# A change to a kernel

A Trainium2 kernel in raw Bass. Each change is traced through the code before it is run; then its result is given, and at the end why.

## The inputs

From the reference program:

~~~python
kernel_name = 'mk_decoder_preln_d1_seqx_r2_f2cef7'
~~~

The reference program's inputs, by name, type and shape:

~~~text
x: float32 [8, 224, 512]
ctx_1024: float32 [8, 750, 512]
mask_1x1xSxS2_fk0: float32 [1, 1, 224, 750]
L0_attn_qkv_w: float32 [1536, 512]
L0_attn_proj_w: float32 [512, 512]
L0_attn_proj_b: float32 [512]
L0_attn_curvature: float32 [1, 4, 1, 1]
L0_xattn_Wq: float32 [512, 512]
L0_xattn_bq: float32 [512]
L0_xattn_Wk: float32 [512, 512]
L0_xattn_bk: float32 [512]
L0_xattn_Wv: float32 [512, 512]
L0_xattn_bv: float32 [512]
L0_xattn_Wo: float32 [512, 512]
L0_xattn_bo: float32 [512]
L0_ffn_w_q: float32 [512, 2048]
L0_ffn_bn_gamma: float32 [2048]
L0_ffn_bn_beta: float32 [2048]
L0_ffn_keys: float32 [8, 128, 2, 128]
L0_ffn_down_embed: float32 [16384, 512]
L0_ffn_up_embed: float32 [16384, 512]
~~~

## The kernel

This version passes the check below. Parts that the changes do not touch are left out, as marked.

~~~python
from contextlib import ExitStack
import concourse.bass as bass
from concourse import mybir
F32 = mybir.dt.float32
U32 = mybir.dt.uint32
ALU = mybir.AluOpType
ACT = mybir.ActivationFunctionType
AX_X = mybir.AxisListType.X
B, S, D = 8, 224, 512
SC = 750
H, HD = 16, 32
N_SDPA, N_HYP, N_COS = 6, 4, 6
N_DOT = N_SDPA + N_COS
HEADS = (*range(N_SDPA), *range(N_SDPA + N_HYP, H), *range(N_SDPA, N_SDPA + N_HYP))
P = 128
KC = D // P
TT = 112
NT = S // TT
CT, NC = 125, SC // 125
# ... lines 20 to 22 left out
HYW = TT + S
LN_EPS = 1e-5
NEG = -3.0e38
SQRT_HD = float(HD) ** 0.5
def spread(ap, axis, n):
    ap = ap.unsqueeze(axis)
    shape = list(ap.shape)
    shape[axis] = n
    return ap.to_broadcast(shape)
class Steps:
    def __init__(self, sem, per):
        self.sem, self.per = sem, per
    def at(self, b, n):
        return b * self.per + n
def self_units():
    return ([(t, h) for t in range(NT) for h in range(N_DOT)]
            + [(t, h) for t in range(NT) for h in range(N_DOT, H)])
UNITS = self_units()
N_SDOT = NT * N_DOT
SELF_QUADS = [UNITS[u][:1] + (UNITS[u][1] // 4,) for u in range(0, NU, 4)]
NQ = NU // 4
TURNS = [0]
for turn_tile, _ in SELF_QUADS:
    TURNS.append(TURNS[-1] + turn_tile + 1)
QKV_ORDER = (0, 1, 3, 4, 2, 5)
N_NORM = N_COS + N_HYP
AHEAD_TILES = (B - 1) * S // P // 2 * 2
EDGE = (B - 1) * S - AHEAD_TILES * P
NRING, NLAST, NSELF = 6, 8, 12
ROOT_AT, LN_AT = 0, 4
RECIP_AT = {10: 0, 12: 1, 14: 2, 18: 4, 20: 3, 22: 5}
LAST_ROUND = N_SDOT // 4
FRONT_PE = {(0, 1): [("qkv_half", 0)], (0, 3): [("qkv_rest", 0), ("qkv", 1)], (1, 1): [("qkv", 2)], (2, 0): [("qkv", 3)],
            (3, 0): [("qkv", 4)], (3, 2): [("keys", 0)], (4, 0): [("qkv", 5)], (4, 2): [("keys", 1)], (5, 0): [("keys", 2)],
            (5, 1): [("turn_qk", 0)], (5, 2): [("turn_qk", 1)], (5, 3): [("turn_qk", 2)], (6, 0): [("keys", 3)],
            (6, 1): [("turn_qk", 3)], (6, 2): [("turn_qk", 4)], (6, 3): [("turn_qk", 5)], (7, 0): [("keys", 4)],
            (7, 3): [("keys", 5)]}
FRONT_DVE = {(1, 0): [("rotate", 0)], (1, 3): [("rotate", 1)], (1, 4): [("add_squares", 0), ("rotate", 2)],
             (2, 3): [("add_squares", 1), ("rotate", 3)], (2, 4): [("add_squares", 2)],
             (3, 3): [("add_squares", 3), ("close_sums", 0)], (4, 3): [("factors", 0)],
             (4, 4): [("scale_qk", 0), ("scale_qk", 1)], (5, 3): [("scale_qk", 2), ("scale_qk", 3)],
             (5, 4): [("keys_turned", 0)], (6, 4): [("keys_turned", 1)]}
FRONT_ACT = {(3, 0): ("values", 0), (3, 2): ("keys_out", 0), (4, 0): ("values", 1), (4, 2): ("keys_out", 1),
             (5, 0): ("keys_out", 2), (5, 1): ("turned", 0), (5, 3): ("turned", 2), (6, 0): ("keys_out", 3),
# ... lines 67 to 72 stand in the diff
            return ctx.enter_context(nc.sbuf_tensor(name, shape, dt))
        def sem(name):
            return ctx.enter_context(nc.semaphore(name))
        def steps(name, per):
            return Steps(sem(name), per)
        acc_flat = acc[:].rearrange("p n d -> p (n d)")
        xn_flat = xn_all[:].rearrange("p n d -> p (n d)")
        xt_flat = xn_t[:].rearrange("p c n -> p (c n)")
        w_qkv = acc_flat[:, 0:3 * KC * D].rearrange("p (c n) -> p c n", c=KC)
        x_in = acc_flat[0:TT, 3 * KC * D:3 * KC * D + NT * D].rearrange("p (t d) -> p t d", t=NT)
        w_proj, w_q, w_k = (xn_flat[:, i * KC * D:(i + 1) * KC * D].rearrange("p (c n) -> p c n", c=KC) for i in range(3))
        v_s = xn_flat[0:TT, 3 * KC * D:3 * KC * D + NT * D].rearrange("p (t d) -> p t d", t=NT)
        ctx_t = xt_flat[:, 0:KC * SC].rearrange("p (c n) -> p c n", c=KC)
        qk = xt_flat[0:TT, KC * SC:KC * SC + 2 * NT * (D + P)].rearrange("p (r n) -> p r n", r=2 * NT)
        rot_at = KC * SC + 2 * NT * (D + P)
        rot = xt_flat[0:TT, rot_at:rot_at + 3 * D].rearrange("p (i d) -> p i d", i=3)
        keys_t = w_in[:].rearrange("p (c n) -> p c n", c=KC + 1)
        w_v = sb("w_v", [P, KC, D])
        w_o = sb("w_o", [P, KC, D])
        proj_b = sb("proj_b", [P, D])
        bv = sb("bv", [P, D])
        bo = sb("bo", [P, D])
        bq = sb("bq", [P, KC])
        bk = sb("bk", [P, KC])
        rot_cos = sb("rot_cos", [TT, NT, HD])
        rot_sin = sb("rot_sin", [TT, NT, HD])
        curv = sb("curv", [P, N_HYP])
        mask = sb("mask", [TT, NT, SC])
        mask_bias = sb("mask_bias", [TT, NT, SC])
        ident = sb("ident", [P, P])
        causal = sb("causal", [TT, S])
        minus_half = sb("minus_half", [TT, NT])
        half = sb("half", [TT, 2 * NT * N_NORM])
        neg_curv = sb("neg_curv", [P, N_HYP])
        inv_curv = sb("inv_curv", [P, N_HYP])
        root_inv_curv = sb("root_inv_curv", [P, N_HYP])
        ones = sb("ones", [TT, 1])
        norm_add = sb("norm_add", [TT, N_NORM])
        factor = sb("factor", [TT, 2 * NT, H])
        k_t = sb("k_t", [P, KC, SC])
        v_c = sb("v_c", [CT, NC, D])
        x_b = sb("x_b", [TT, NT, D])
        x_n = sb("x_n", [TT, NT, D])
        act_t = sb("act_t", [P, KC, S])
# ... lines 117 to 127 left out
        x2_n = flat[:, 0:NT * D].rearrange("p (t d) -> p t d", t=NT)
# ... lines 129 to 132 left out
        squares = rot[:, 0:2, N_SDPA * HD:D]
# ... lines 134 to 141 left out
        x1 = sb("x1", [TT, NT, D])
# ... lines 143 to 204 left out
        v_done = steps("v_done", NC)
        v_ready = steps("v_ready", NC)
# ... lines 207 to 246 left out
        last = B - 1
# ... lines 248 to 270 left out
        def _(sp):
            def weight(dst, src, loaded):
                sp.dma_start(dst[:], src.rearrange("(c p) n -> p c n", p=P)).then_inc(loaded, 16)
            def next_inputs(b):
# ... lines 275 to 277 left out
                sp.wait_ge(v_done.sem, v_done.at(b, NC))
# ... lines 279 to 286 left out
            def experts_in():
# ... lines 288 to 300 left out
                for half in range(2):
                    first_w = a["ffn_wq"].rearrange("(c p) (f n) -> f p c n", p=P, n=P)[bass.ds(half * HF, 1)]
                    sp.dma_start(w_in[:, half * KC * P:(half + 1) * KC * P].rearrange("p (c n) -> p c n", c=KC),
                                 first_w.rearrange("o p c n -> (o p) c n")).then_inc(first_w_in, 16)
                for half in range(2):
                    first_k = a["keys_t"].rearrange("p (f n) -> f p n", n=NK)[bass.ds(half * HF, 1)]
# ... lines 307 to 316 left out
            for part in range(3):
                cols = slice(part * D, (part + 1) * D)
# ... lines 319 to 338 left out
        def _(pe):
# ... lines 340 to 346 left out
            def qkv(b, n, part=None):
# ... lines 348 to 359 left out
                for kc in {None: range(KC), 0: range(KC // 2), 1: range(KC // 2, KC)}[part]:
                    mm = nc.tensor.matmul(rows_bank(b, n)[0:TT, :], act_t[:, kc, t * TT:(t + 1) * TT],
                                          w_qkv[:, kc, third * D:(third + 1) * D],
# ... lines 363 to 389 left out
            def turn_qk(b, g):
# ... lines 391 to 401 left out
                for c in range(KC if r < 2 else 2):
                    src = qk[:, 2 * t + r, c * P:(c + 1) * P] if r < 2 else qk[:, 2 * t + c, D:D + P]
                    mm = nc.tensor.transpose(qk_bank(b, g)[:, c * TT:(c + 1) * TT], src, ident[0:TT, 0:TT])
                mm.then_inc(qk_tr.sem, 1)
            def front(b, q, place):
                if b is None:
                    return
                for stage, part in FRONT_PE.get((q, place), ()):
# ... lines 410 to 419 left out
            def hyp_scores(b, t):
# ... lines 421 to 423 left out
                for c in (KC - 1, KC):
                    for hh in range(N_HYP):
                        rows = head_rows_of(hh)
                        mm = nc.tensor.matmul(bank[hh][0:TT, 0:nk], q_s[rows, c, t * TT:(t + 1) * TT],
                                              keys_t[rows, c, 0:nk], start=(c == KC - 1), stop=(c == KC))
# ... lines 429 to 441 left out
            def values_group(b, j, prev, parts=range(KC)):
                if parts[0] == 0:
                    if j == 0:
                        pe.wait_ge(k_ready.sem, k_ready.at(b, 7))
                    elif j == 1 and prev is not None:
                        pe.wait_ge(x2_ready.sem, x2_ready.at(prev, NT))
                    else:
                        pe.wait_ge(v_ready.sem, v_ready.at(b, j))
                for kc in parts:
                    mm = nc.tensor.matmul(ps_y[0:CT, :], ctx_t[:, kc, j * CT:(j + 1) * CT], w_v[:, kc, :],
                                          start=(kc == 0), stop=(kc == KC - 1))
                if parts[-1] == KC - 1:
                    mm.then_inc(v_done.sem, 1)
# ... lines 455 to 463 left out
            def self_scores(b, s):
# ... lines 465 to 470 left out
                for i in range(4):
                    rows = head_rows_of(i)
                    mm = nc.tensor.matmul(bank[i][0:TT, 0:nk], q_s[rows, c, t * TT:(t + 1) * TT],
                                          keys_t[rows, c, 0:nk], start=True, stop=True)
# ... lines 475 to 492 left out
                else:
                    pe.wait_ge(k_ready.sem, k_ready.at(b, 2 * KC))
                for j in range(t + 1):
                    for i in range(4):
                        h = 4 * c + i
                        mm = nc.tensor.matmul(out_rows(i), v_s[:, j, h * HD:(h + 1) * HD],
                                              prob_s[:, s % 2, j, i, :], start=(j == 0), stop=(j == t))
                mm.then_inc(pv_done.sem, 1)
            def cross_scores(b, q, part):
                t, c = q % NT, q // NT
                if part == 1 or q >= 1:
                    pe.wait_ge(cs_masked.sem, cs_masked.at(b, 4 * q + 2 * part))
                for i in range(4):
                    rows = head_rows_of(i)
                    mm = nc.tensor.matmul(bank[i][0:TT, 0:HC], q_t[rows, c, t * TT:(t + 1) * TT],
                                          k_t[rows, c, part * HC:(part + 1) * HC], start=True, stop=True)
                mm.then_inc(cs_done.sem, 1)
            def cross_turn(b, u):
                pe.wait_ge(cp_ready.sem, cp_ready.at(b, u + 1))
                for i in range(2):
                    n = 2 * u + i
                    out = turn_bank[turn_place(n)]
                    if turn_place(n) == 2 and n % 8 == 2:
                        pe.wait_ge(co_ready.sem, co_ready.at(b, u // 4))
                    elif u >= 1:
                        pe.wait_ge(cpt_ready.sem, cpt_ready.at(b, turn_before(n) + 1))
                    for j in range(3):
                        o = (3 * i + j) * CT
                        mm = nc.tensor.transpose(out[0:CT, j * TT:(j + 1) * TT], cross_rows(b, u, 1)[:, 0, o:o + CT],
                                                 ident[0:TT, 0:TT])
                    mm.then_inc(cp_tr.sem, 1)
            def cross_weigh(b, q):
                if q >= 1:
                    pe.wait_ge(co_ready.sem, co_ready.at(b, q))
                else:
                    pe.wait_ge(so_ready.sem, so_ready.at(b, NQ))
                for j in range(NC):
                    if j % 3 == 0:
                        pe.wait_ge(cpt_ready.sem, cpt_ready.at(b, 8 * q + 6 + j // 3 + 1))
                    for i in range(4):
                        h = q // NT * 4 + i
                        mm = nc.tensor.matmul(out_rows(i), v_c[:, j, h * HD:(h + 1) * HD],
                                              prob_t[0:CT, i, j * TT:(j + 1) * TT], start=(j == 0),
                                              stop=(j == NC - 1))
# ... lines 537 to 544 stand in the diff
                    values_group(b, s - 2, prev)
                elif s == NC + 1:
                    keys_group(b, 7)
            def middle(b, prev):
                pe.wait_ge(q_turned.sem, q_turned.at(b, 2 * NT))
                pe.wait_ge(k_turned.sem, k_turned.at(b, NT))
                if prev is not None:
                    pe.wait_ge(k_ready.sem, k_ready.at(b, 6))
                    pe.wait_ge(cs_masked.sem, cs_masked.at(prev, NU))
                hyp_scores(b, 0)
                if prev is not None:
                    cross_weigh(prev, NQ - 2)
                else:
                    keys_group(b, START_KEYS + 1)
                hyp_scores(b, 1)
                if prev is not None:
                    for u in (NU - 4, NU - 3):
                        cross_turn(prev, u)
                else:
                    keys_group(b, START_KEYS + 2)
                self_scores(b, 0)
                keys_group(b, 6 if prev is not None else 7)
                if prev is not None:
                    for u in (NU - 2, NU - 1):
                        cross_turn(prev, u)
                    cross_weigh(prev, NQ - 1)
                self_scores(b, 1)
                values_group(b, 0, prev)
                if prev is not None:
                    spread_sums(prev, 1)
                for s in range(1, NQ + 2):
                    if 2 <= s < N_SDOT // 4:
                        self_scores(b, s)
                    fill(b, s, prev)
                    if 1 <= s <= NQ:
                        if s == 1 and prev is not None:
                            pe.wait_ge(act_ready.sem, act_ready.at(prev, 3 * NT))
                        self_turn(b, s - 1)
                    if s == NQ + 1:
                        spread_sums(b, 0)
                    if s >= 2:
                        self_weigh(b, s - 2, prev)
                for t in range(NT):
                    if t == 1:
# ... lines 589 to 592 left out
                values_group(b, NC - 1, prev, range(KC - 1))
# ... lines 594 to 599 left out
                values_group(b, NC - 1, prev, range(KC - 1, KC))
# ... lines 601 to 606 left out
            def turn_edge():
                pe.wait_ge(xn_edge_in, 16)
                pe.wait_ge(v_ready.sem, v_ready.at(last, NC))
# ... lines 610 to 695 left out
            def first_front():
                for n, j in enumerate(QKV_ORDER):
# ... lines 698 to 726 left out
        def _(dve):
# ... lines 728 to 773 left out
            def factors(b):
                dve.wait_ge(norms_ready.sem, norms_ready.at(b, 1))
                nc.vector.tensor_scalar(sums[:, :, 0:N_COS], norms[:, :, 0:N_COS], 1e-12, None, ALU.max)
                times = qk[:, :, D:].rearrange("p r (h d) -> p r h d", d=HD)
# ... lines 778 to 785 left out
            def scale_qk(b, r):
                view = qk[:, r, 0:D].rearrange("p (h d) -> p h d", h=H)
# ... lines 788 to 794 left out
            def front(b, q, place):
                if b is None:
                    return
                for stage, part in FRONT_DVE.get((q, place), ()):
# ... lines 799 to 813 left out
            def values_out(b, j):
                dve.wait_ge(v_done.sem, v_done.at(b, j + 1))
                nc.vector.tensor_tensor(v_c[:, j, :], ps_y[0:CT, :], bv[0:CT, :], ALU.add)\
                    .then_inc(v_ready.sem, 1)
# ... lines 818 to 832 left out
                                            spread_out(b, k, t)[:, 0:KC * TT].rearrange("p (c n) -> p c n", c=KC),
                                            ALU.mult)\
                        .then_inc(act_ready.sem, 1)
            def residual_2(b, t):
                if t == 0:
                    dve.wait_ge(x1b_ready.sem, x1b_ready.at(b, 1))
                dve.wait_ge(proj_done.sem, proj_done.at(b, NT + t + 1))
                nc.vector.tensor_tensor(x2[:, t, :], cross_bank(b, t)[0:TT, :], x_b[:, t, :], ALU.add)\
                    .then_inc(x2_ready.sem, 1)
            def output_stats(b, tiles=range(NT)):
                for t in tiles:
                    nc.vector.bn_stats(stats[:, t, :], x2[:, t, :])
                nc.vector.drain()
                for t in tiles:
                    nc.vector.bn_aggr(mean_var[:, t, :], stats[:, t, :])
                nc.vector.drain()
                cols = slice(tiles[0], tiles[-1] + 1)
                nc.vector.tensor_scalar(var_eps[:, cols], mean_var[:, cols, 1], LN_EPS, None, ALU.add)\
                    .then_inc(x2_var_ready.sem, 1)
            def output_normed(b, tiles=range(NT)):
                dve.wait_ge(x2_rstd_ready.sem, x2_rstd_ready.at(b, 1 + tiles[0]))
                for t in tiles:
                    nc.vector.tensor_scalar(x2_n[:, t, :], x2[:, t, :], mean_var[:, t, 0:1], rstd[:, t:t + 1],
                                            ALU.subtract, ALU.mult).then_inc(x2n_ready.sem, 1)
            def hyp_arg(b, g):
                t, hh = g // N_HYP, g % N_HYP
                nk = (t + 1) * TT
                dve.wait_ge(hyp_done.sem, hyp_done.at(b, t + 1))
                nc.vector.tensor_scalar(hyp_part(arg, t, hh), by_tile(bank[hh][0:TT, 0:nk]),
                                        neg_curv[0:TT, hh:hh + 1], 1.0 + 1e-7, ALU.mult, ALU.max)\
                    .then_inc(arg_ready.sem, 1)
            def shift(b, u):
                t, h = UNITS[u]
                nk = (t + 1) * TT
                if u < N_SDOT:
                    dve.wait_ge(s_done.sem, s_done.at(b, u // 4 + 1))
                    src = by_tile(bank[u % 4][0:TT, 0:nk])
                else:
                    src = hyp_part(hyp, t, h - N_DOT)
                if u >= NSELF:
                    dve.wait_ge(p_tr.sem, p_tr.at(b, TURNS[(u - NSELF) // 4 + 1]))
                dve.sem_inc(passed_dve, 1)
                nc.vector.tensor_tensor_reduce(by_tile(rows_s[:, u % NSELF, 0:nk]), src,
                                               by_tile(causal_of(t)), -1.0, 3.4e38,
# ... lines 877 to 884 stand in the diff
                    values_out(b, s - 2)
                if s == 3 and prev is not None:
                    output_stats(prev)
                if s == NC and prev is not None:
                    output_normed(prev)
            def middle(b, prev):
                if prev is not None:
                    shifted(prev, NU - 4)
                for g in range(N_HYP):
                    hyp_arg(b, g)
                if prev is not None:
                    shifted(prev, NU - 3)
                for g in range(N_HYP, N_HYP * NT):
                    hyp_arg(b, g)
                if prev is not None:
                    for u in (NU - 2, NU - 1):
                        shifted(prev, u)
                for u in range(4):
                    shift(b, u)
                dve.wait_ge(arg1_ready.sem, arg1_ready.at(b, 1))
                nc.vector.scalar_tensor_tensor(hyp, arg, -1.0, hyp, ALU.add, ALU.mult)\
                    .then_inc(hyp_sq_ready.sem, 1)
                if prev is not None:
                    inverses(prev, 1)
                for u in range(4, 8):
                    shift(b, u)
                values_out(b, 0)
                if prev is not None:
                    outputs(prev, 1)
                for s in range(1, NQ + 1):
                    for u in range(max(4 * s, 8), 4 * s + 4) if s < LAST_ROUND else range(4 * s, NU) if s == LAST_ROUND else ():
                        if u in RECIP_AT:
                            i = RECIP_AT[u]
                            if i == 0:
                                dve.wait_ge(hyp_scaled.sem, hyp_scaled.at(b, 1))
                            part = hyp[:, i // 2, (i % 2) * 2 * TT:(i % 2 + 1) * 2 * TT]
                            nc.vector.reciprocal(part, part)
                            nc.vector.drain()
                        shift(b, u)
                    fill(b, s, prev)
                inverses(b, 0)
                outputs(b, 0)
            def tail(b):
# ... lines 928 to 940 left out
                values_out(b, NC - 1)
# ... lines 942 to 1237 left out
        def _(pool):
# ... lines 1239 to 1261 left out
            def front(b):
                root(b, 0, slice(0, NT))
                for r in range(2 * NT):
                    pool.wait_ge(rot_parts.sem, rot_parts.at(b, r + 1))
                    nc.gpsimd.tensor_tensor(qk[:, r, 0:D], rot_a[:, r % 2, :], rot_b, ALU.add)\
                        .then_inc(rot_ready.sem, 1)
                    pool.wait_ge(rot_ready.sem, rot_ready.at(b, r + 1))
                    heads = qk[:, r, N_SDPA * HD:D]
# ... lines 1270 to 1304 left out
HF = 8
KD = 128
NK = 128
TOP = 8
NF = 2 * HF
TOK = B * S
NTF = TOK // P
# ... lines 1312 to 1315 left out
RING = 6
HU = TOP // 2
SPT = TOP // HU
NV = NTF * SPT
ND = TOP // HU
# ... lines 1321 to 1323 left out
PIECE_AT = {n0: i for i, (n0, n1) in enumerate(PIECES)}
def build_experts(nc, a, out, x2_dram, x2n_dram, acc, xn_all, xn_t, w_in, keys, gamma, beta, stats, ps_q, ps_m, ps_out, ident):
    with ExitStack() as ctx:
# ... lines 1327 to 1330 left out
        rows = sb("rows", [P, RING, HU, 2 * D])
# ... lines 1332 to 1338 left out
        q_t = sb("q_t", [P, TOK])
        best = sb("best", [P, 2, NTF, TOP])
        best_at = sb("best_at", [P, 2, NTF, TOP], U32)
        best_at_f = sb("best_at_f", [P, 2, NTF, TOP])
        top = sb("top", [P, NTF, TOP])
        at = sb("at", [P, NTF, TOP], U32)
        at_xy = sb("at_xy", [P, 2, PICK], U32)
        at_f = sb("at_f", [P, 2, PICK])
        chosen = sb("chosen", [P, 2, PICK])
        eight = sb("eight", [P, TOP])
        soft = sb("soft", [P, NTF, TOP])
        soft_sum = sb("soft_sum", [P, NTF])
        idx_next = sb("idx_next", [P, PICK], U32)
        gate_next = sb("gate_next", [P, PICK])
        idx = sb("idx", [P, PICK], U32)
        gate = sb("gate", [P, PICK])
        hidden = sb("hidden", [P, 2, HU])
        active = sb("active", [P, 2, HU])
        weight = sb("weight", [P, 2, HU])
        diag = sb("diag", [P, TOP, P])
        x2_in = sem("x2_in")
        ident_made = sem("ident_made")
        iota_ready = sem("iota_ready")
        w_loaded = [sem(f"w_loaded{s}") for s in range(2)]
        q_done = sem("q_done")
        bn_var = sem("bn_var")
        bn_std = sem("bn_std")
        affine_ready = sem("affine_ready")
        q_ready = sem("q_ready")
        sims_made = sem("sims_made")
        searched = sem("searched")
        soft_in = sem("soft_in")
        soft_out = sem("soft_out")
        idx_ready = sem("idx_ready")
        idx_here = sem("idx_here")
        rows_in = [sem(f"rows_in{g}") for g in range(RING)]
        rows_used = sem("rows_used")
        hidden_ready = sem("hidden_ready")
        active_ready = sem("active_ready")
        weight_ready = sem("weight_ready")
        diag_ready = sem("diag_ready")
        acc_done = sem("acc_done")
        out_stored = sem("out_stored")
        passed_dve = sem("passed_dve")
# ... lines 1383 to 1390 stand in the diff
            return ps_q[c]
        def sims_out(head, half, g):
            if head == 0 and half == 0:
                return ps_q[g // 2][:, (g % 2) * TPB * NK:(g % 2 + 1) * TPB * NK]
            return ps_m[g % 2][:, 0:TPB * NK]
        def sims_needed(head, half, g):
            if head == 0 and half == 0:
                return min(g // 2 * 2 + 2, NG)
            return NG * nth(head, half) + g + 1
        FIRST_SEARCHES = [(half, g) for n0, n1 in PIECES for half in range(2) for g in range(n0 // TPB, n1 // TPB)]
        def first_searched(half, g):
            return FIRST_SEARCHES.index((half, g)) + 1
        def piece_of(n0, n1):
            n = n1 - n0
            pair = q_t[:, 0:n * TOP * TOP].rearrange("p (t x y) -> p t x y", x=TOP, y=TOP)
            match = q_t[:, 0:2 * n * TOP * TOP].rearrange("p (s t k j) -> p s t k j", s=2, k=TOP, j=TOP)
            return pair, match
        def group(g):
            return range(g * TPB, min(NTF, (g + 1) * TPB))
        assert NTF % TPB == 0
        PE_STEPS = {k: [] for k in range(40)}
        DVE_STEPS = {k: [] for k in range(40)}
        for half, (p0, m0) in enumerate(((0, 12), (12, 23))):
            for i in range(2 * QC):
                PE_STEPS[p0 + i].append(("project", half, i))
            for c in range(QC):
                DVE_STEPS[p0 + 2 * c + 3].append(("count", half, c))
            DVE_STEPS[p0 + 10].append(("affine", half, 0))
            for g in range(NG):
                PE_STEPS[m0 + g].append(("match", half, g))
                DVE_STEPS[m0 + g + 2].append(("search", half, g))
        for k, part in ((32, 0), (33, 1), (34, 2), (35, 3)):
            DVE_STEPS[k].append(("pairs", 0, part))
        for k, part in ((36, 0), (36, 1), (37, 2), (38, 3), (39, 4)):
            DVE_STEPS[k].append(("choice", 0, part))
# ... lines 1426 to 1432 stand in the diff
                    2: [("search", 1, 3), ("search", 1, 4)], 3: [("search", 1, 5), ("search", 1, 6)],
                    4: [("pairs", 0, 0), ("pairs", 0, 1)], 5: [("pairs", 0, 2), ("pairs", 0, 3)],
                    6: [("choice", 0, 0), ("choice", 0, 1)], 7: [("choice", 0, 2), ("choice", 0, 3), ("choice", 0, 4)]}
        REST_ACT = {5: [("soften", 0, 0)]}
# ... lines 1437 to 1455 stand in the diff
            for h in range(HF):
                for v in range(NV):
                    def step():
                        for head, k in steps_in(h, v):
                            steps(head, k)
                    unit(h, v // SPT, v % SPT, step)
            finish()
        block = ctx.enter_context(nc.Block())
        @block.sync
        def _(sp):
            w_v = a["ffn_wq"].rearrange("(c p) (f n) -> f p c n", p=P, n=KD)
            k_v = a["keys_t"].rearrange("p (f n) -> f p n", n=NK)
            def block_in(head, half):
                f = head + half * HF
                src = w_v[bass.ds(f, 1)].rearrange("o p c n -> (o p) c n")
                sp.dma_start(w_q[:, half], src).then_inc(w_loaded[half], 16)
                src = k_v[bass.ds(f, 1)].rearrange("o p n -> (o p) n")
                sp.dma_start(keys[:, half], src).then_inc(w_loaded[half], 16)
            for dst, src in ((xn_all, x2n_dram), (acc, x2_dram)):
                sp.dma_start(dst[:, AHEAD_TILES:NTF, :], src.rearrange("(n p) d -> p n d", p=P)[:, AHEAD_TILES:NTF, :])\
                    .then_inc(x2_in, 16)
            for h in range(HF - 1):
                for half in range(2):
                    sp.wait_ge(sims_made, NG * nth(h, half) + NG)
                    block_in(h + 1, half)
            for t in range(NTF):
                sp.wait_ge(acc_done, NTF * (HF - 1) + t + 1 + 2)
                sp.dma_start(out.rearrange("b s d -> (b s) d")[t * P:(t + 1) * P, :], acc[:, t, :])\
                    .then_inc(out_stored, 16)
            sp.wait_ge(out_stored, 16 * NTF)
        @block.gpsimd
        def _(pool):
            nc.gpsimd.memset(ident[:], 0.0).then_inc(ident_made, 1)
            pool.wait_ge(ident_made, 1)
            nc.gpsimd.affine_select(out=ident[:], in_=ident[:], compare_op=ALU.not_equal, fill=1.0, base=0,
                                    pattern=[[-1, P]], channel_multiplier=1).then_inc(ident_made, 1)
            nc.gpsimd.iota(eight[:], [[1, TOP]], channel_multiplier=0, allow_small_or_imprecise_dtypes=True)\
                .then_inc(iota_ready, 1)
            table = a["experts"]
            for h in range(HF):
                for v in range(NV):
                    if h == 0 and v % SPT == 0 and v // SPT in PIECE_AT:
                        pool.wait_ge(idx_ready, PIECE_AT[v // SPT] + 1)
                        pool.sem_inc(passed_pool, 1)
                    if h >= 1 and v == 0:
                        pool.wait_ge(idx_ready, h + len(PIECES))
                        pool.sem_inc(passed_pool, 1)
                    if h >= 1 and v % (NV // 2) == 0:
# ... lines 1504 to 1518 stand in the diff
                n, c, part = nth(head, half), i // 2, i % 2
                if i == 0 and head >= 1:
                    pe.wait_ge(w_loaded[half], 32 * head)
                if part == 0:
                    if n == 2:
                        pe.wait_ge(searched, first_searched(0, min(2 * c + 1, NG - 1)))
                    elif n >= 3:
                        pe.wait_ge(q_ready, QC * (n - 1) + c + 1)
                for kc in (2 * part, 2 * part + 1):
                    mm = nc.tensor.matmul(q_bank(head, half, c)[:, 0:QN], w_q[:, half, kc, :], xn_t[:, kc, c * QN:(c + 1) * QN],
                                          start=(kc == 0), stop=(kc == KC - 1))
                if part == 1:
                    mm.then_inc(q_done, 1)
            def match_keys(head, half, g):
                n = nth(head, half)
                last_c = min(QC, -(-P * TPB * (g + 1) // QN))
                pe.wait_ge(q_ready, QC * n + (QC if n == 0 else max(2, last_c) if n == 1 else last_c))
                if n == 1 and g >= 2:
                    pe.wait_ge(searched, first_searched(1, g - 2))
                elif n >= 2:
                    pe.wait_ge(searched, NG * n + g - 1)
                for i in group(g):
                    mm = nc.tensor.matmul(sims_out(head, half, g)[:, (i % TPB) * NK:(i % TPB + 1) * NK],
                                          q_t[:, i * P:(i + 1) * P], keys[:, half, :], start=True, stop=True)
                mm.then_inc(sims_made, 1)
            def steps(head, k):
                for stage, half, part in steps_of(PE_STEPS, REST_PE, head, k):
# ... lines 1546 to 1557 stand in the diff
            def first_head():
                for i in range(2, 2 * QC):
                    project(0, 1, i)
                for g in range(NG):
                    match_keys(0, 0, g)
                for g in range(REST[0] // TPB):
                    match_keys(0, 1, g)
            pe.sem_inc(rows_used, 2 * RING)
            pe.sem_inc(q_done, QC + 1)
            first_head()
            run_heads(steps, unit, lambda: None)
        @block.vector
        def _(dve):
            def count(head, half, c):
                dve.wait_ge(q_done, QC * nth(head, half) + c + 1)
                nc.vector.bn_stats(stats[:, c, :], q_bank(head, half, c)[:, 0:QN])
                if c == QC - 1:
                    nc.vector.drain()
                    nc.vector.bn_aggr(mean_var[:], stats[:].rearrange("p c n -> p (c n)"))
                    nc.vector.drain()
                    nc.vector.tensor_scalar(var_eps[:], mean_var[:, 1:2], BN_EPS, None, ALU.add).then_inc(bn_var, 1)
            def affine(head, half):
                f = head + half * HF
                dve.wait_ge(bn_std, nth(head, half) + 1)
                nc.vector.reciprocal(rstd[:], std[:])
                nc.vector.drain()
                nc.vector.tensor_tensor(scale[:], rstd[:], gamma[:, bass.ds(f, 1)], ALU.mult)
                nc.vector.drain()
                nc.vector.tensor_tensor(shift[:], mean_var[:, 0:1], scale[:], ALU.mult)
                nc.vector.drain()
                nc.vector.tensor_tensor(shift[:], beta[:, bass.ds(f, 1)], shift[:], ALU.subtract)\
                    .then_inc(affine_ready, 1)
            def search(head, half, g):
                dve.wait_ge(sims_made, sims_needed(head, half, g))
                dve.sem_inc(passed_dve, 1)
                def sims(i):
                    return sims_out(head, half, g)[:, (i % TPB) * NK:(i % TPB + 1) * NK]
                for i in group(g):
                    nc.vector.max(best[:, half, i, :], sims(i))
                nc.vector.drain()
                for i in group(g):
                    last = nc.vector.max_index(best_at[:, half, i, :], best[:, half, i, :], sims(i))
                last.then_inc(searched, 1)
            def pairs(head, part, n0=0, n1=NTF):
# ... lines 1602 to 1628 left out
                    for s in range(2):
                        nc.vector.tensor_tensor(match[:, s].rearrange("p t k j -> p (t k) j"),
                                                spread(at_f[:, s, picks], 2, TOP),
                                                spread(eight[:], 1, (n1 - n0) * TOP), ALU.is_equal)
                elif part == 2:
                    for s in range(2):
                        nc.vector.tensor_tensor(match[:, s], match[:, s], spread(best_at_f[:, s, n0:n1], 2, TOP),
                                                ALU.mult)
                elif part == 3:
                    for s in range(2):
                        nc.vector.tensor_reduce(chosen[:, s, picks], match[:, s].rearrange("p t k j -> p (t k) j"),
                                                AX_X, ALU.add)
                else:
                    picked, gates = (idx, gate) if head == 0 else (idx_next, gate_next)
                    nc.vector.scalar_tensor_tensor(picked[:, picks], chosen[:, 0, picks], float(NK),
                                                   chosen[:, 1, picks], ALU.mult, ALU.add).then_inc(idx_ready, 1)
                    dve.wait_ge(soft_out, PIECE_AT[n0] + 1 if head == 0 else head + len(PIECES))
                    nc.vector.tensor_reduce(soft_sum[:, n0:n1], soft[:, n0:n1], AX_X, ALU.add)
                    nc.vector.drain()
                    nc.vector.reciprocal(soft_sum[:, n0:n1], soft_sum[:, n0:n1])
                    nc.vector.drain()
                    nc.vector.tensor_tensor(gates[:, picks].rearrange("p (t k) -> p t k", k=TOP), soft[:, n0:n1],
                                            spread(soft_sum[:, n0:n1], 2, TOP), ALU.mult)
            def steps(head, k):
                n0, n1 = REST if head == 0 else (0, NTF)
                for stage, half, part in steps_of(DVE_STEPS, REST_DVE, head, k):
                    if stage == "count":
                        count(head, half, part)
                    elif stage == "affine":
                        affine(head, half)
                    elif stage == "search":
                        search(head, half, part)
                    elif stage == "pairs":
                        pairs(head, part, n0, n1)
                    else:
                        choice(head, part, n0, n1)
            def add_rows(h, t):
                if h < 0:
                    return
                dve.wait_ge(rows_used, 2 * (NV * h + SPT * (t + 1) + RING))
                nc.vector.tensor_tensor(acc[:, t, :], acc[:, t, :], ps_out[t % 2][:], ALU.add).then_inc(acc_done, 1)
            def unit(h, t, s, step):
                v = SPT * t + s
# ... lines 1672 to 1680 stand in the diff
                if v == 0 and h >= 1:
                    nc.vector.drain()
                    nc.vector.tensor_copy(gate[:], gate_next[:])
                    nc.vector.drain()
                if s == 0:
                    add_rows(*two_before(h, t))
                step()
                dve.wait_ge(active_ready, NV * h + v + 1)
                nc.vector.tensor_tensor(weight[:, b, :], active[:, b, :], gate[:, HU * v:HU * (v + 1)], ALU.mult)\
                    .then_inc(weight_ready, 1)
            def add_last():
                for t in (NTF - 2, NTF - 1):
                    add_rows(HF - 1, t)
            def first_head():
                count(0, 0, QC - 1)
                affine(0, 0)
                for c in range(QC):
                    count(0, 1, c)
                affine(0, 1)
                dve.wait_ge(iota_ready, 1)
                for n0, n1 in PIECES[:-1]:
                    for half in range(2):
                        for g in range(n0 // TPB, n1 // TPB):
                            search(0, half, g)
                    for part in range(4):
                        pairs(0, part, n0, n1)
                    for part in range(5):
                        choice(0, part, n0, n1)
                nc.vector.drain()
            dve.sem_inc(acc_done, 2)
            first_head()
            run_heads(steps, unit, add_last)
        @block.scalar
        def _(act):
            def root(head, half):
                act.wait_ge(bn_var, nth(head, half) + 1)
                nc.scalar.activation(std[:], var_eps[:], ACT.Sqrt).then_inc(bn_std, 1)
            def affine(head, half):
                n = nth(head, half)
                act.wait_ge(affine_ready, n + 1)
                for c in range(QC):
                    if n >= 1:
                        act.wait_ge(sims_made, NG * (n - 1) + min(NG, -(-QN * (c + 1) // (P * TPB))))
# ... lines 1724 to 1736 left out
            def unit(h, t, s, step):
                v = SPT * t + s
                b = v % 2
                act.wait_ge(hidden_ready, NV * h + v + 1)
                nc.scalar.activation(active[:, b, :], hidden[:, b, :], ACT.Gelu_apprx_tanh).then_inc(active_ready, 1)
                act.wait_ge(weight_ready, NV * h + v + 1)
                act.wait_ge(rows_used, 2 * (NV * h + v - ND + 1 + RING))
                for k in range(HU):
                    nc.scalar.activation(diag[:, HU * (v % ND) + k, :], ident[:], ACT.Copy, scale=weight[:, b, k:k + 1])\
# ... lines 1746 to 1755 left out
def build(nc, a, out):
    x2_dram = nc.dram_tensor("x2_dram", [TOK, D], F32, kind="Internal").ap()
    x2n_dram = nc.dram_tensor("x2n_dram", [TOK, D], F32, kind="Internal").ap()
    with ExitStack() as ctx:
        def sb(name, shape):
            return ctx.enter_context(nc.sbuf_tensor(name, shape, F32))
        acc = sb("acc", [P, NTF, D])
        xn_all = sb("xn_all", [P, NTF, D])
# ... lines 1764 to 1780 left out
def kernel(**inputs):
# ... lines 1782 to 1785 left out
    rows = np.concatenate([np.arange(h * HD, (h + 1) * HD) for h in HEADS])
    qkv = inputs["L0_attn_qkv_w"].reshape(3, D, D)[:, rows, :].reshape(3 * D, D)
# ... lines 1788 to 1791 left out
    arrays = {
# ... lines 1793 to 1796 left out
        "w_proj_t": inputs["L0_attn_proj_w"][:, rows].T,
# ... lines 1798 to 1813 left out
    out = nc.dram_tensor("out_0", (B, S, D), mb.dt.float32, kind="ExternalOutput").ap()
    build(nc, aps, out)
    return run(nc, [{"in_" + k: v for k, v in arrays.items()}], core_ids=[0]).results[0]["out_0"]
~~~

## The check

Each version is built for the chip and then run in the instruction-level simulator with its race detector on. The run must end, and the outputs must be finite and agree with the reference within bounds. A version can fail by a data race, a semaphore race, a deadlock, NaN or inf, wrong values, a read of memory that it has not written, or a refusal by the build. The simulator fills memory that was never written with NaN and refuses most reads of bytes that still belong to an earlier tile. The race detector takes semaphore waits and drains, with what follows from them, as order. Queue order serves between TensorE's matmuls and transposes, except in the row-tile case below; on another engine it does not order a compute instruction's write after an earlier compute instruction's read, whatever the distance. It also counts as data races, when nothing orders them, two engines on one PSUM bank and 32-partition quadrant, reads included; two matmuls from different row tiles of one tiling mode into one bank and quadrant; and two Pool instructions in which different Q7 cores both read or both write the same 16 partitions, the cores being counted from each operand's start partition. A wait on an engine's compute instruction covers its earlier compute instructions. Most reads of SBUF or PSUM bytes last written under another tensor's name are refused, padding included.

## Change 1, to the kernel above

~~~diff
--- before.py
+++ after.py
@@ -67,6 +67,7 @@
              (6, 1): ("turned", 3), (6, 3): ("turned", 5), (7, 0): ("keys_out", 4), (7, 3): ("keys_out", 5)}
 FRONT_FIRST = ((5, 0), (6, 0))
 START_KEYS = 4
+START_VALUES = {1: 1, 3: 2, 5: 3, 7: 4}
 def build_attention(nc, a, x2_dram, x2n_dram, acc, xn_all, xn_t, w_in, keys, gamma, beta, q_stats, ps_s, ps_t, ps_o, ps_y):
     with ExitStack() as ctx:
         def sb(name, shape, dt=F32):
@@ -537,8 +538,8 @@
                 mm.then_inc(cpv_done.sem, 1)
             def fill(b, s, prev):
                 if prev is None:
-                    if s < NC - 1:
-                        values_group(b, s, prev)
+                    if s in START_VALUES:
+                        values_group(b, START_VALUES[s], prev)
                 elif s in (1, 2):
                     cross_out(prev, s - 1)
                 elif 3 <= s < NC + 1:
@@ -877,8 +878,8 @@
                                                ALU.add, ALU.min, neg_max[:, u:u + 1]).then_inc(s_shifted.sem, 1)
             def fill(b, s, prev):
                 if prev is None:
-                    if s < NC - 1:
-                        values_out(b, s)
+                    if s in START_VALUES:
+                        values_out(b, START_VALUES[s])
                 elif s in (1, 2):
                     residual_2(prev, s - 1)
                 elif 3 <= s < NC + 1:
@@ -1383,8 +1384,8 @@
         passed_pool = sem("passed_pool")
         def nth(head, half):
             return 2 * head + half
-        def uses(slot):
-            return (NV - 1 - slot) // RING + 1
+        def turn(h, v):
+            return divmod(NV * h + v, RING)
         def q_bank(head, half, c):
             if head == 0 and half == 1:
                 return (ps_m[0], ps_m[1], ps_out[0], ps_out[1])[c]
@@ -1426,7 +1427,8 @@
         ACT_STEPS = {9: [("root", 0, 0)], 10: [("affine", 0, 0)], 21: [("root", 1, 0)], 22: [("affine", 1, 0)],
                      35: [("soften", 0, 0)]}
         N_STEPS = 40
-        LAST_AT = 20
+        LEAD = 20
+        AHEAD = 0
         REST = PIECES[-1]
         REST_PE = {0: [("match", 1, 3), ("match", 1, 4)], 3: [("match", 1, 5), ("match", 1, 6)]}
         REST_DVE = {0: [("search", 0, 3), ("search", 0, 4)], 1: [("search", 0, 5), ("search", 0, 6)],
@@ -1437,19 +1439,22 @@
         FIRST_REST = ((0,), (1,), (2,), (3,), (4, 5), (6, 7))
         def steps_of(table, rest, head, k):
             return (rest if head == 0 else table).get(k, ())
-        START_AT = 1
-        def unit_of(head, k):
-            if head == 1:
-                return START_AT + k // 2
-            return NV * (head - 1) - (NV - LAST_AT) + 1 + k * NV // N_STEPS
-        DEAL = {}
-        for v, found in enumerate(FIRST_REST):
-            DEAL[v] = [(0, k) for k in found]
-        for head in range(1, HF):
-            for k in range(N_STEPS):
-                DEAL.setdefault(unit_of(head, k), []).append((head, k))
+        FIRST_TURNS = [min(N_STEPS, max(0, 2 * (v - 2))) for v in range(NV + 1)]
+        SECOND_TURNS = [0, 1, 2, 4, 5, 7, 8, 10, 11, 13, 14, 16, 18, 20]
+        SECOND_AT = NV - len(SECOND_TURNS) + 1
         def steps_in(h, v):
-            return DEAL.get(NV * h + v, ())
+            if h == 0:
+                found = [(0, k) for k in (FIRST_REST[v] if v < len(FIRST_REST) else ())]
+                found += [(1, k) for k in range(FIRST_TURNS[v], FIRST_TURNS[v + 1])]
+                if v >= SECOND_AT:
+                    found += [(2, k) for k in range(SECOND_TURNS[v - SECOND_AT], SECOND_TURNS[v - SECOND_AT + 1])]
+                return found
+            found = []
+            if h + 1 < HF and v + LEAD < N_STEPS:
+                found.append((h + 1, v + LEAD))
+            if h + 2 < HF and v >= NV - LEAD:
+                found.append((h + 2, v - NV + LEAD))
+            return found
         def two_before(h, t):
             return (h, t - 2) if t >= 2 else (h - 1, NTF - 2 + t)
         def run_heads(steps, unit, finish):
@@ -1504,15 +1509,15 @@
                         part = slice(v // (NV // 2) * PICK // 2, (v // (NV // 2) + 1) * PICK // 2)
                         nc.gpsimd.tensor_copy(idx[:, part], idx_next[:, part]).then_inc(idx_here, 1)
                         pool.wait_ge(idx_here, 2 * (h - 1) + v // (NV // 2) + 1)
-                    last = v - RING if v >= RING else v + (NV - 1 - v) // RING * RING - NV
+                    slot = turn(h, v)[1]
                     for k in range(HU):
                         if k % 2 == 0:
-                            pool.wait_ge(rows_used, 2 * (NV * h + last + RING) + k // 2 + 1)
+                            pool.wait_ge(rows_used, 2 * (NV * h + v) + k // 2 + 1)
                             pool.sem_inc(passed_pool, 1)
                         e = v * HU + k
-                        pool.indirect_dma_start(rows[:, v % RING, k, :], None, table[:, :],
+                        pool.indirect_dma_start(rows[:, slot, k, :], None, table[:, :],
                                                 bass.IndirectOffsetOnAxis(ap=idx[:, e:e + 1], axis=0))\
-                            .then_inc(rows_in[v % RING], 16)
+                            .then_inc(rows_in[slot], 16)
         @block.tensor
         def _(pe):
             def project(head, half, i):
@@ -1546,12 +1551,13 @@
                     (project if stage == "project" else match_keys)(head, half, part)
             def unit(h, t, s, step):
                 v = SPT * t + s
+                slot = turn(h, v)[1]
                 step()
                 if s == 0:
                     pe.wait_ge(acc_done, NTF * h + t + 1)
                 for k in range(HU):
                     pe.wait_ge(diag_ready, HU * (NV * h + v) + k + 1)
-                    mm = nc.tensor.matmul(ps_out[t % 2][:], diag[:, HU * (v % ND) + k, :], rows[:, v % RING, k, D:],
+                    mm = nc.tensor.matmul(ps_out[t % 2][:], diag[:, HU * (v % ND) + k, :], rows[:, slot, k, D:],
                                           start=(s == 0 and k == 0), stop=(s == SPT - 1 and k == HU - 1))
                     if k % 2 == 1:
                         mm.then_inc(rows_used, 1)
@@ -1672,9 +1678,10 @@
                 b = v % 2
                 if h == 0 and v == SPT * AHEAD_TILES:
                     dve.wait_ge(x2_in, 32)
-                dve.wait_ge(rows_in[v % RING], 16 * HU * (uses(v % RING) * h + v // RING + 1))
+                turns, slot = turn(h, v)
+                dve.wait_ge(rows_in[slot], 16 * HU * (turns + 1))
                 for k in range(HU):
-                    down = rows[:, v % RING, k, 0:D]
+                    down = rows[:, slot, k, 0:D]
                     last = nc.vector.tensor_tensor_reduce(down, down, xn_all[:, t, :], 1.0, 0.0, ALU.mult, ALU.add,
                                                           hidden[:, b, k:k + 1])
                 last.then_inc(hidden_ready, 1)
~~~

### Trace

1. The hunks in order.
   - `START_VALUES` is a new dict {1:1, 3:2, 5:3, 7:4}.
   - PE `fill` and DVE `fill` for the first batch use it: `ps_y`, `v_c`, `v_done`, `v_ready`.
   - `uses` becomes `turn(h, v) = divmod(NV*h+v, RING)`: slots of `rows`, `rows_in`.
   - `LAST_AT` becomes `LEAD = 20`; `AHEAD = 0` is new.
   - `steps_in` is rebuilt with `FIRST_TURNS`, `SECOND_TURNS`, `SECOND_AT`. This re-times all router stages: `q_t`, `ps_q`, `ps_m`, `best`, `stats`, `scale`, `idx_next`, `gate_next`.
   - Pool gathers, PE `unit` and DVE `unit` use the new slot, with new `rows_used` and `rows_in` values.

2. First-batch values. NT=2, H=16, so 32 units, NQ=8, NC=6. PE `fill` runs for s=1..9 and DVE `fill` for s=1..8; key 7 lies in both. Groups in order are 0 (middle), 1 to 4 (s=1,3,5,7) and 5 (end). `values_group(b, j)` waits `v_ready.at(b, j)`, met by `values_out(j-1)`, which is always earlier on DVE. `values_out(j)` waits `v_done` j+1 from the same s on PE.

3. Can PE and DVE block each other there? At s=3 DVE first does shifts 12..15, which need `s_done` 4 (`self_scores(3)`, before PE's fill) and TURNS[1] (`self_turn(0)`, PE s=1). At s=6 DVE does 24..31, the last needing TURNS[5], reached by `self_turn(4)` at PE s=5. At s=7 DVE has no shift, and PE `fill(7)` precedes `self_turn(6)`. No cycle. All six groups still occur, so SP's `v_done.at(b, NC)` and the tail's waits keep their values. `inverses(b, 0)` still follows the last early `values_out` on DVE. The body of `spread_sums` is left out; its s=9 place is unchanged.

4. Ring constants: TOK=1792, NTF=14, HU=4, SPT=2, NV=28, RING=6. With g=28h+v, Pool waits `rows_used >= 2g + k//2 + 1`. PE starts it at 12 and adds 2 a unit, so unit g-6's pair k//2 gives 12+2(g-6)+k//2+1 = 2g+k//2+1, exact. For g=0..5 the most asked is 12, met by the initial `sem_inc`. At h=1, v=0: g=28, slot 4, previous user g=22, also slot 4.

5. Does that wait also cover DVE's in-place write of `rows[..., 0:D]`? PE's matmul for g-6 waits `diag_ready`, ACT's diag waits `weight_ready`, and that follows `hidden_ready` on DVE. Covered.

6. `rows_in[slot]`: each turn brings 4 DMAs of 16, so 64(turns+1). For g=28, turns=4, asks 320; slot 4 was used by g=4,10,16,22 and 28, five times 64. The next turn's DMAs start only after PE consumed this turn, which follows DVE's wait, so no foreign increment can fill the count. The Trainium skill's DMA page warns about two DMAs sharing a semaphore; here the wait is for the whole set in flight.

7. `idx` overwrite by Pool's copy. At (h,0) the gather before waited for units through 28h-7, which is v=21 of the previous head, past v=13 whose indices lie in the first half. At (h,14) units through 28h+7 are done, so the second half's users are done. Closed.

8. `steps_in` coverage. FIRST_TURNS gives head 1 two steps a unit: v=2 has 0,1 and v=21 has 38,39, all 40 once. SECOND_TURNS has 14 entries, SECOND_AT=15, so v=15 has step 0, v=21 has 8,9, v=22 has 10, v=25 has 14,15 and v=27 has 18,19. At h=1 head 2 takes 20..39 at v=0..19; head 3 takes 0..19 at v=8..27. Head 7 gets 0..19 at h=5 and 20..39 at h=6; `h + 2 < HF` stops there. No index runs out: the largest is SECOND_TURNS[13].

9. Two heads now overlap: head A at step k beside head B at k-28. `NG`=7 and `QC`=4 fit the tables. Does B's half 0 affine (step 10) overwrite `q_t` while DVE still uses it as `match` scratch? B's 10 falls with A's 38, `choice` part 3, the last reader of `match`. The list puts `(h + 1, v + LEAD)` first, so DVE runs part 3 before `affine(B)`. ACT's affine waits `affine_ready, n + 1`, raised after it, which covers part 3. A's step 39 reads `chosen` and `soft`, not `q_t`. Closed, with no room to spare. For h=0, head 1 ends at v=21 and head 2's step 10 is at v=22.

10. Head 0's remainder against head 1: head 0's choice ends at v=5, and head 1's step 10 is at v=7. `project` for n=2 starts at v=2 and waits `first_searched(0, ...)` for the `ps_q` banks; the search for c=0 is in DVE's `first_head`, and those for the other banks are DVE steps at v=0 and 1.

11. PE banks and weights. B's project half 0 (with A 28..35) writes `ps_q` and waits `q_ready, QC*(n-1)+c+1`, A's half 1 affine at step 22. At h=0 that is v=13, before v=15. A's matches and searches use `ps_m`; B's matches begin at step 12, A's 40. So `sims_made`, `searched` and `q_done` rise in order of n, as their values assume. SP reloads `w_q` and `keys` of each half after that half's last match (steps 18 and 29), before B needs them at 0 and 12.

12. Statistics: B's counts at 3..9 meet A's 31..37, after A's affine at 22. `affine(B)` waits `bn_std`, so ACT's `root(B)`, queued after ACT's affine of A, is complete; `scale` and `shift` are free. `best` is rewritten at B 14, A 42, after A's choice; at h=0, v=25 against v=21.

13. Could the doubled steps deadlock? Root and affine stay in separate units: head 1 has 9 at v=6, 10 at v=7, 21 at v=12 and 22 at v=13; head 2 has 9 at v=21, 10 at v=22, then 21 and 22 at h=1, v=1 and 2. Soften 35 (v=19) precedes choice part 4 (v=21). Head 2 at v=25: PE match 3 waits `searched` for search 1, which DVE runs in unit 25 needing only match 1 from v=24. At v=26 searches 2 and 3 need matches from v=25. The exact place of ACT's `step()` is left out; a call after the diag loop fits all of these.

14. `idx_next` for head h+1 is written at (h, 19). Pool copied its last half at (h, 14), and DVE has waited on gathers issued after `idx_here`, so the copy is over. `gate_next` was copied by DVE at (h, 0). Pool's wait for `h + len(PIECES)` at (h, 0) is met at (h-1, 19), or (0, 21) for head 1.

15. Removed names `uses`, `LAST_AT`, `START_AT`, `DEAL` and `unit_of` have no remaining printed reader. `AHEAD` is unused and is not `AHEAD_TILES`. No buffer grows, and operand shapes are unchanged.

16. No fault was found. The riskiest new access is ACT writing head B's queries into `q_t` beside head A's choice; `act.wait_ge(affine_ready, n + 1)` with the list order closes it. The continuous ring closes exactly on `2 * (NV * h + v) + k // 2 + 1`. What remains is the left-out code in `choice`, `pairs` and ACT's `unit`. The forecast is a pass.

Verdict before the run: it passes the check (chance of passing: 86 in 100).

### Result

The version passed the check.

## Why change 1 passed

A near version deadlocked:

~~~text
DeadlockException: Deadlock detected!
simulate(): machine quiescent with 22 timeline(s) still parked — deadlock:
  Core 0: ACT waits for DVE, DVE waits for ACT.
  Core 0: ACT is stuck at I-24965 (EventSemaphore, just before kernel.py:1752): e_weight_ready (Sem215) is 6 and must be >= 7. DVE I-21781 (TensorTensor, kernel.py:1696) would add 1, but comes 7 instructions after I-21773, where DVE is stuck; 217 more instructions would add to it.
  Core 0: DVE is stuck at I-21773 (Reciprocal, kernel.py:1588): e_bn_std (Sem197) is 2 and must be >= 3. ACT I-24971 (Activation, kernel.py:1724) would add 1, but comes 6 instructions after I-24965, where ACT is stuck; 13 more instructions would add to it.
[cut]
~~~

From that version to this one:

~~~diff
--- before.py
+++ after.py
@@ -1440,6 +1440,6 @@
         def steps_of(table, rest, head, k):
             return (rest if head == 0 else table).get(k, ())
-        FIRST_TURNS = [0, *(min(N_STEPS, 2 * max(0, v - 1) if v < 6 else 10 + (30 * (v - 5) + 16) // 17) for v in range(NV))]
-        SECOND_TURNS = [0, 1, 2, 3, 4, 5, 6, 7, 8, 10, 12, 13, 14, 15, 16, 17, 18, 20]
+        FIRST_TURNS = [min(N_STEPS, max(0, 2 * (v - 2))) for v in range(NV + 1)]
+        SECOND_TURNS = [0, 1, 2, 4, 5, 7, 8, 10, 11, 13, 14, 16, 18, 20]
         SECOND_AT = NV - len(SECOND_TURNS) + 1
         def steps_in(h, v):
~~~

The riskiest spot is the handshake between ACT and DVE inside one unit. DVE runs `step()` before it raises `weight_ready`. A DVE "affine" step waits `bn_std`, which ACT's "root" step raises. ACT waits `weight_ready` before its own steps: the message puts the root Activation six instructions behind that wait. So root and affine of one half must fall in different units. This follows from the code and the message.

The passing `FIRST_TURNS` gives two steps a unit from v=2. Head 1 has 8,9 at v=6 and 10,11 at v=7, then 20,21 at v=12 and 22,23 at v=13. Root 9 and affine 10 are split, as are 21 and 22.

The near list gives `FIRST_TURNS[6]` = 8 and `FIRST_TURNS[7]` = 10 + 46 // 17 = 12, so unit 6 holds 8 to 11, root and affine together. ACT stands at `e_weight_ready` 6, needing 7, which is unit 6; DVE stands at `e_bn_std` 2, needing 3, which is `nth(1, 0) + 1`. Its unit 12 would hold 21 and 22 (21 to 23), the same fault again; not run. Its `SECOND_TURNS` keeps 9 and 10 apart (v=19 and v=20).

On a chip. No chip run of this version is shown, and a pass in the simulator leaves that open.

The trace in hindsight. The forecast was right. Step 13 decided it: "Root and affine stay in separate units", with 9 at v=6, 10 at v=7, 21 at v=12 and 22 at v=13, which recounts correctly, as do head 2's v=21 and v=22. That separation is what the near version lost. Step 16 ranked the `q_t` reuse as riskiest, while the near run failed at the step 13 spacing and says nothing of `q_t`. Step 13 rested on the left-out place of ACT's `step()`; the near message supports its reading, the root Activation coming after the `weight_ready` wait. Steps 3 and 16 leave the body of `spread_sums` and left-out parts of `choice` and `pairs` unseen; the pass settles those for the simulator only.

To carry over. When router steps are re-dealt over units, list for each unit the steps whose DVE wait is met by an ACT step, and check that the ACT step falls in an earlier unit, since here ACT's steps come after its wait for DVE's result of the same unit.
